# FFN weight quantisation prologue spread over the first five pipeline steps, with odd rows of both halves divided on GpSimd

A Trainium2 kernel in raw Bass, reviewed for correctness before it was run.

## The reference

~~~python
import numpy as np
import jax
import jax.numpy as jnp
def _softmax(x, axis=-1):
    return jax.nn.softmax(x, axis=axis)
def _gelu(x):
    return jax.nn.gelu(x, approximate=True)
def _silu(x):
    return jax.nn.silu(x)
def _sigmoid(x):
    return jax.nn.sigmoid(x)
def _layernorm(x, axis=-1, eps=1e-05):
    m = jnp.mean(x, axis=axis, keepdims=True)
    v = jnp.var(x, axis=axis, keepdims=True)
    return (x - m) / jnp.sqrt(v + eps)
def _scatter_add(tgt, idx, src, axis=0):
    return tgt.at[idx].add(src)
def _segment_sum(src, seg, n):
    return jax.ops.segment_sum(src, seg, n)
kernel_name = 'mk_adaln_ffn_d1_seqx_r4_39654d'
def setup_inputs(seed: int=0):
    np.random.seed(seed)
    _w = jnp.asarray
    def _rec_inputs():
        import jax
        import jax.numpy as jnp
        _rk = jax.random.key(seed)
        x = -0.000125 + 0.9999 * jax.random.normal(jax.random.fold_in(_rk, 1), (64, 64, 1024), jnp.float32)
        _lenS = 64 - jax.random.randint(jax.random.fold_in(_rk, 7), (64,), 0, max(1, 64 // 4) + 1, jnp.int32)
        _lenS2 = 64 - jax.random.randint(jax.random.fold_in(_rk, 8), (64,), 0, max(1, 64 // 4) + 1, jnp.int32)
        cond_128 = 0.0061147 + 1.02565 * jax.random.normal(jax.random.fold_in(_rk, 11), (64, 128), jnp.float32)
        fside_S_0 = -0.022604 + 0.987366 * jax.random.normal(jax.random.fold_in(_rk, 12), (64,), jnp.float32)
        return (x, cond_128, fside_S_0)
    x, cond_128, fside_S_0 = _rec_inputs()
    def _L0_cond_setup():
        import jax, jax.numpy as jnp
        import numpy as np
        from jax import lax
        N, C_IN, L = (32, 64, 1024)
        C_OUT, K, GROUPS = (64, 9, 4)
        C_DIM, PAD, STRIDE = (128, 4, 1)
        key = jax.random.key(seed)
        k1, k2, k3, k4, k5 = jax.random.split(key, 5)
        x = jax.random.normal(k1, (N, C_IN, L), dtype=jnp.float32)
        c = jax.random.normal(k2, (N, C_DIM), dtype=jnp.float32)
        weight = jax.random.normal(k3, (C_OUT, C_IN // GROUPS, K), dtype=jnp.float32)
        c_weight = jax.random.normal(k4, (C_OUT, C_DIM), dtype=jnp.float32)
        bias = jax.random.normal(k5, (C_OUT,), dtype=jnp.float32)
        return {'x': x, 'c': c, 'weight': weight, 'c_weight': c_weight, 'bias': bias}
    _L0_cond_all = _L0_cond_setup()
    _L0_cond_in = {k: v for k, v in _L0_cond_all.items() if k in ('weight', 'c_weight')}
    del _L0_cond_all
    def _L0_ffn_setup():
        import jax, jax.numpy as jnp
        import numpy as np
        def _fake_quant(x, bits, axis):
            bound = float(2 ** (bits - 1) - 1)
            absmax = jax.lax.stop_gradient(jnp.max(jnp.abs(x), axis=axis, keepdims=True))
            scale = absmax / bound
            scale = jnp.where(scale == 0.0, jnp.ones_like(scale), scale)
            s = x / scale
            clipped = jnp.clip(s, -bound, bound)
            rounded = clipped + jax.lax.stop_gradient(jnp.round(clipped) - clipped)
            return rounded * scale
        key = jax.random.key(seed)
        k1, k2, k3 = jax.random.split(key, 3)
        B, S, D, F = (4, 512, 1024, 1024)
        x = jax.random.normal(k1, (B, S, D), dtype=jnp.float32)
        kernel = jax.random.normal(k2, (D, F), dtype=jnp.float32) / np.sqrt(D)
        bias = jax.random.normal(k3, (F,), dtype=jnp.float32) * 0.01
        return {'x': x, 'kernel': kernel, 'bias': bias}
    _L0_ffn_all = _L0_ffn_setup()
    _L0_ffn_in = {k: v for k, v in _L0_ffn_all.items() if k in ('kernel', 'bias')}
    del _L0_ffn_all
    return {'x': x, 'cond_128': cond_128, 'fside_S_0': fside_S_0, 'L0_cond_weight': _L0_cond_in['weight'], 'L0_cond_c_weight': _L0_cond_in['c_weight'], 'L0_ffn_kernel': _L0_ffn_in['kernel'], 'L0_ffn_bias': _L0_ffn_in['bias']}
def reference(x, cond_128, fside_S_0, L0_cond_weight, L0_cond_c_weight, L0_ffn_kernel, L0_ffn_bias):
    import jax
    import jax.numpy as jnp
    def _L0_cond_ref(x, c, weight, c_weight, bias):
        import jax, jax.numpy as jnp
        import numpy as np
        from jax import lax
        N, C_IN, L = (32, 64, 1024)
        C_OUT, K, GROUPS = (64, 9, 4)
        C_DIM, PAD, STRIDE = (128, 4, 1)
        out = lax.conv_general_dilated(x, weight, window_strides=(STRIDE,), padding=[(PAD, PAD)], dimension_numbers=('NCH', 'OIH', 'NCH'), feature_group_count=GROUPS)
        ctx = jnp.einsum('nd,od->no', c, c_weight)
        out = out + ctx[:, :, None] + bias[None, :, None]
        return out
    def _L0_ffn_ref(x, kernel, bias):
        import jax, jax.numpy as jnp
        import numpy as np
        def _fake_quant(x, bits, axis):
            bound = float(2 ** (bits - 1) - 1)
            absmax = jax.lax.stop_gradient(jnp.max(jnp.abs(x), axis=axis, keepdims=True))
            scale = absmax / bound
            scale = jnp.where(scale == 0.0, jnp.ones_like(scale), scale)
            s = x / scale
            clipped = jnp.clip(s, -bound, bound)
            rounded = clipped + jax.lax.stop_gradient(jnp.round(clipped) - clipped)
            return rounded * scale
        xq = _fake_quant(x, bits=8, axis=-1)
        kq = _fake_quant(kernel, bits=8, axis=0)
        y = jnp.einsum('bsd,df->bsf', xq, kq)
        bq16 = _fake_quant(bias, bits=16, axis=-1)
        y = y + bq16[None, None, :]
        out = _fake_quant(y, bits=8, axis=-1)
        return out
    x = x + _L0_ffn_ref(_L0_cond_ref(x, cond_128, L0_cond_weight, L0_cond_c_weight, fside_S_0), L0_ffn_kernel, L0_ffn_bias)
    return x
_drawn_inputs = setup_inputs
def setup_inputs(seed=0):
    import zlib
    import numpy as np
    out = dict(_drawn_inputs(seed))
    spreads = {}
    factors = {'L0_ffn_bias': 52.705}
    for name, (base, spread) in spreads.items():
        noise = np.random.default_rng([zlib.crc32(name.encode()), seed]).standard_normal(out[name].shape)
        drawn = base * np.exp(spread * noise) if base else spread * noise
        out[name] = jnp.asarray(drawn.astype(out[name].dtype))
    for name, factor in factors.items():
        out[name] = (out[name] * factor).astype(out[name].dtype)
    return out
~~~

## The kernel before

This version passed the check below.

~~~python
from contextlib import ExitStack
import concourse.bass as bass
from concourse import mybir
ALU = mybir.AluOpType
ACT = mybir.ActivationFunctionType
F32 = mybir.dt.float32
F32R = mybir.dt.float32r
BF16 = mybir.dt.bfloat16
I16 = mybir.dt.int16
AX_X = mybir.AxisListType.X
P = 128
N, C, L = 64, 64, 1024
GROUPS, TAPS, C_DIM = 4, 9, 128
CG = C // GROUPS
Q = P // CG
BLOCKS = L // Q
WIN = BLOCKS + 1
PAD = TAPS // 2
TILES = N * C // P
NG = 2 * GROUPS
F = 1024
HALF = 512
PARTS = 3
CK = PARTS * TILES
TINY = 2.0 ** -126
DENSE = 4
LEVELS = DENSE + 1
SUM = DENSE + 2
STORE = SUM + 1
UNROLL = 4
RING = 4
def build(nc, xw, xr, wt, cond_t, cw_t, cond_bias, ker, bias, out):
    with ExitStack() as ctx:
        def sb(name, shape, dt):
            return ctx.enter_context(nc.sbuf_tensor(name, shape, dt))
        def ps(name, shape, dt=F32):
            return ctx.enter_context(nc.psum_tensor(name, shape, dt))
        def sem(name):
            return ctx.enter_context(nc.semaphore(name))
        ident = sb("ident", [P, P], F32)
        ident_b = sb("ident_b", [P, P], BF16)
        ones = sb("ones", [P, P], F32)
        warm = sb("warm", [P, 2], F32)
        select = sb("select", [CK, TILES], BF16)
        w_raw = sb("w_raw", [P, 2, Q, GROUPS, CG], F32)
        w_hi = sb("w_hi", [P, 2, GROUPS, Q, CG], F32R)
        w_lo = sb("w_lo", [P, 2, GROUPS, Q, CG], F32R)
        condt = sb("condt", [C_DIM, N], F32)
        cond3 = sb("cond3", [C_DIM, 2, PARTS, TILES], F32)
        cwt = sb("cwt", [C_DIM, C], F32)
        cbias = sb("cbias", [CK, C], F32)
        ctx_f = sb("ctx_f", [CK, 2, C], F32)
        ctx_rest = sb("ctx_rest", [CK, 2, 2, C], F32)
        ctx_part = sb("ctx_part", [CK, PARTS, 2, C], BF16)
        ctx3 = sb("ctx3", [CK, 2, GROUPS, Q, CG], BF16)
        k_raw = sb("k_raw", [P, Q, F], F32)
        k_max = sb("k_max", [P, F], F32)
        k_maxt = sb("k_maxt", [P, Q], F32)
        k_scale = sb("k_scale", [P, Q], F32)
        k_inv = sb("k_inv", [P, Q], F32)
        k_scale_b = sb("k_scale_b", [P, F], F32)
        k_inv_b = sb("k_inv_b", [P, F], F32)
        k_int = sb("k_int", [P, Q, HALF], I16)
        kq = sb("kq", [P, Q, F], BF16)
        b_row = sb("b_row", [P, F], F32)
        b_stat = sb("b_stat", [P, 4], F32)
        b_int = sb("b_int", [P, F], I16)
        bq = sb("bq", [P, F], F32)
        xwin = sb("xwin", [P, RING, NG * WIN], F32)
        x_hi = sb("x_hi", [P, 2, 2, GROUPS, WIN], F32R)
        x_lo = sb("x_lo", [P, 2, 2, GROUPS, WIN], F32R)
        col_max = sb("col_max", [P, 2, NG], F32)
        row_max = sb("row_max", [NG, 2, CG], F32)
        scale_s = sb("scale_s", [NG, 2, CG], F32)
        inv_s = sb("inv_s", [NG, 2, CG], F32)
        inv_q = sb("inv_q", [NG, 2, Q, CG], F32)
        scale_d = sb("scale_d", [NG, 2, NG, CG], F32)
        spread = sb("spread", [P, UNROLL, NG + 1], F32)
        a_int = sb("a_int", [P, 2, NG * BLOCKS], I16)
        a_lev = sb("a_lev", [P, 2, NG * BLOCKS], BF16)
        a_t = sb("a_t", [P, RING, Q, NG, CG], BF16)
        y = sb("y", [P, 2, F], F32)
        y_max = sb("y_max", [P, 2], F32)
        y_scale = sb("y_scale", [P, 2], F32)
        y_inv = sb("y_inv", [P, 2], F32)
        y_int = sb("y_int", [P, 2, F], I16)
        xrow = sb("xrow", [P, 2, F], F32)
        o_sb = sb("o_sb", [P, RING, F], F32)
        conv_ps = ps("conv_ps", [P, 2, 2, HALF])
        dense_ps = ps("dense_ps", [P, 2, HALF])
        small_ps = ps("small_ps", [P, HALF])
        turn_ps = ps("turn_ps", [P, NG, P], BF16)
        s = {name: sem(name) for name in (
            "cond_in", "w_in", "b_in", "ones_made", "ident_made", "ident_b_made", "warm_made",
            "select_made", "cond_made",
            "ctx_mm", "ctx_sum", "ctx_p1", "ctx_r1", "ctx_p2", "ctx_r2", "ctx_p3", "ctx_made",
            "w_hi_made", "w_made", "k_max_made", "k_turned", "k_maxt_made", "k_scale_made",
            "k_inv_made", "k_inv_spread", "k_inv_copied", "k_scale_spread", "k_scale_copied",
            "k_rounded", "k_divided", "k_rounded_act", "k_made", "b_max_made", "b_scale_made", "b_inv_made",
            "b_rounded", "b_made",
            "hi_made", "lo_made", "conv_made", "col_max_made", "col_turned", "row_max_made",
            "scale_made", "inv_made", "inv_repeated", "diag_made", "inv_spread", "inv_copied",
            "spread_copied", "a_rounded",
            "a_lev_made", "a_turned", "a_made", "dense_made", "scaled", "biased0", "biased1",
            "y_max_made", "y_scale_made", "y_inv_made", "y_rounded", "y_dequantised", "summed")}
        xwin_in = [sem(f"xwin_in{i}") for i in range(RING)]
        xrow_in = [sem(f"xrow_in{i}") for i in range(2)]
        k_in = [sem(f"k_in{i}") for i in range(2)]
        stored = [sem(f"stored{i}") for i in range(RING)]
        block = ctx.enter_context(nc.Block())
        def wait(eng, name, value):
            if isinstance(value, int) and value <= 0:
                return
            eng.wait_ge(s[name] if isinstance(name, str) else name, value)
        def steps(eng, step, first, last):
            lo = 2 * UNROLL
            hi = TILES - UNROLL
            for k in range(first, lo):
                step(k, k % UNROLL, k // UNROLL)
            with eng.Fori(lo // UNROLL, hi // UNROLL) as turn:
                for ph in range(UNROLL):
                    step(turn * UNROLL + ph, ph, turn)
            for k in range(hi, last):
                step(k, k % UNROLL, k // UNROLL)
        def there(t):
            return not isinstance(t, int) or 0 <= t < TILES
        def first_steps(k, n):
            return isinstance(k, int) and k == n
        def transfers(turn, ph, ahead, ring):
            return turn * (UNROLL // ring) + (ph + ahead) // ring + 1
        def half(h):
            return slice(h * HALF, (h + 1) * HALF)
        k_rows = ker.rearrange("(b q) f -> b q f", q=Q)
        @block.sync
        def _(sp):
            for ch in range(2):
                sp.dma_start(w_raw[:, ch].rearrange("p q g o -> p (q g o)"), wt[ch]
                             ).then_inc(s["w_in"], 16)
            sp.dma_start(xwin[:, 0, :], xw[0]).then_inc(xwin_in[0], 16)
            sp.dma_start(k_raw[:, :, half(0)], k_rows[:, :, half(0)]).then_inc(k_in[0], 16)
            sp.dma_start(xwin[:, 1, :], xw[1]).then_inc(xwin_in[1], 16)
            sp.dma_start(k_raw[:, :, half(1)], k_rows[:, :, half(1)]).then_inc(k_in[1], 16)
            for t in range(2, RING):
                sp.dma_start(xwin[:, t, :], xw[t]).then_inc(xwin_in[t], 16)
            sp.dma_start(b_row[:], bias.partition_broadcast(P)).then_inc(s["b_in"], 16)
            def step(k, ph, turn):
                if there(k + RING - 1) and not first_steps(k, 0):
                    wait(sp, "lo_made", k)
                    at = (ph + RING - 1) % RING
                    sp.dma_start(xwin[:, at, :], xw[k + RING - 1]).then_inc(xwin_in[at], 16)
                if there(k - SUM + 2):
                    wait(sp, "summed", k - SUM + 1)
                    sp.dma_start(xrow[:, ph % 2, :], xr[k - SUM + 2]
                                 ).then_inc(xrow_in[ph % 2], 16)
                if there(k - STORE):
                    wait(sp, "summed", k - STORE + 1)
                    at = (ph - STORE) % RING
                    sp.dma_start(out[k - STORE], o_sb[:, at, :]).then_inc(stored[at], 16)
            steps(sp, step, 0, TILES + STORE)
            for at in range(RING):
                sp.wait_ge(stored[at], 16 * (TILES // RING))
        @block.gpsimd
        def _(pool):
            pool.memset(ones[:], 1.0).then_inc(s["ones_made"], 1)
            pool.wait_ge(s["ones_made"], 1)
            pool.affine_select(out=ident[:], in_=ones[:], compare_op=ALU.is_equal, fill=0.0,
                               base=0, pattern=[[-1, P]], channel_multiplier=1
                               ).then_inc(s["ident_made"], 1)
            def step(k, ph, turn):
                t = k - SUM
                if there(t):
                    wait(pool, "y_dequantised", t + 1)
                    wait(pool, xrow_in[ph % 2], 16 * transfers(turn, ph, -SUM, 2))
                    o = o_sb[:, (ph - SUM) % RING, :]
                    pool.tensor_tensor(o, o, xrow[:, ph % 2, :], ALU.add).then_inc(s["summed"], 1)
                t = k + 1
                if there(t):
                    wait(pool, "hi_made", t + 1)
                    wait(pool, "conv_made", t - 1)
                    pool.tensor_tensor(x_lo[:, (ph + 1) % 2].rearrange("p n g b -> p (n g b)"),
                                       xwin[:, (ph + 1) % RING, :],
                                       x_hi[:, (ph + 1) % 2].bitcast(F32)
                                       .rearrange("p n g b -> p (n g b)"), ALU.subtract
                                       ).then_inc(s["lo_made"], 1)
                if first_steps(k, 2):
                    pool.wait_ge(s["k_inv_copied"], 2)
                    for q in range(1, Q, 2):
                        pool.tensor_tensor(k_raw[:, q, half(1)], k_raw[:, q, half(1)],
                                           k_inv_b[:, half(1)], ALU.mult
                                           ).then_inc(s["k_divided"], 1)
                t = k - DENSE
                if there(t):
                    wait(pool, "b_made", 1)
                    wait(pool, "scaled", 2 * t + 1)
                    pool.tensor_tensor(y[:, ph % 2, half(0)], y[:, ph % 2, half(0)],
                                       bq[:, half(0)], ALU.add).then_inc(s["biased0"], 1)
            steps(pool, step, -1, TILES + SUM)
        @block.scalar
        def _(act):
            act.dma_start(condt[:], cond_t).then_inc(s["cond_in"], 16)
            act.dma_start(cwt[:], cw_t).then_inc(s["cond_in"], 16)
            act.dma_start(cbias[:], cond_bias.partition_broadcast(CK)).then_inc(s["cond_in"], 16)
            act.wait_ge(s["ones_made"], 1)
            act.activation(warm[:], ones[:, 0:2], ACT.Copy, scale=ones[:, 2:3]
                           ).then_inc(s["warm_made"], 1)
            act.wait_ge(s["w_in"], 32)
            for ch in range(2):
                act.copy(w_hi[:, ch], w_raw[:, ch].rearrange("p q g o -> p g q o")
                         ).then_inc(s["w_hi_made"], 1)
            def k_copy(h):
                act.wait_ge(s["k_inv_spread"], h + 1)
                act.copy(k_inv_b[:, half(h)], dense_ps[:, h, :]).then_inc(s["k_inv_copied"], 1)
                act.wait_ge(s["k_scale_spread"], h + 1)
                act.copy(k_scale_b[:, half(h)], dense_ps[:, h, :]
                         ).then_inc(s["k_scale_copied"], 1)
            def k_cast(h):
                for q in range(Q):
                    if h == 0:
                        act.wait_ge(s["k_rounded"], q + 1)
                    elif q % 2 == 0:
                        act.wait_ge(s["k_rounded"], Q + q // 2 + 1)
                    else:
                        act.wait_ge(s["k_divided"], q // 2 + 1)
                        act.copy(k_int[:, q], k_raw[:, q, half(1)]).then_inc(s["k_rounded_act"], 1)
                        act.wait_ge(s["k_rounded_act"], q // 2 + 1)
                    act.copy(kq[:, q, half(h)], k_int[:, q]).then_inc(s["k_made"], 1)
            def bias_levels():
                act.wait_ge(s["b_inv_made"], 1)
                act.activation(b_int[:], b_row[:], ACT.Copy, scale=b_stat[:, 2:3]
                               ).then_inc(s["b_rounded"], 1)
                act.wait_ge(s["b_rounded"], 1)
                act.activation(bq[:], b_int[:], ACT.Copy, scale=b_stat[:, 1:2]
                               ).then_inc(s["b_made"], 1)
            def step(k, ph, turn):
                t, at = k - 2, ph % 2
                if there(t):
                    wait(act, "a_rounded", t + 1)
                    wait(act, "a_turned", t - 1)
                    act.copy(a_lev[:, at], a_int[:, at]).then_inc(s["a_lev_made"], 1)
                t = k + 1
                if there(t):
                    wait(act, xwin_in[(ph + 1) % RING], 16 * transfers(turn, ph, 1, RING))
                    wait(act, "conv_made", t - 1)
                    wait(act, "lo_made", t - 1)
                    act.copy(x_hi[:, (ph + 1) % 2].rearrange("p n g b -> p (n g b)"),
                             xwin[:, (ph + 1) % RING, :]).then_inc(s["hi_made"], 1)
                t = k - 2
                if there(t):
                    wait(act, "a_turned", t + 1)
                    wait(act, "dense_made", 2 * (t - RING) + 2)
                    act.copy(a_t[:, (ph - 2) % RING].rearrange("b q j o -> b j q o"),
                             turn_ps[:].rearrange("b j (q o) -> b j q o", q=Q)
                             ).then_inc(s["a_made"], 1)
                t, at = k - LEVELS, (ph - LEVELS) % 2
                if there(t):
                    wait(act, "y_dequantised", t - 1)
                    wait(act, "y_inv_made", t + 1)
                    act.activation(y_int[:, at], y[:, at, :], ACT.Copy, scale=y_inv[:, at:at + 1]
                                   ).then_inc(s["y_rounded"], 1)
                    o_at = (ph - LEVELS) % RING
                    wait(act, stored[o_at], 16 * (transfers(turn, ph, -LEVELS, RING) - 1))
                    wait(act, "y_rounded", t + 1)
                    act.activation(o_sb[:, o_at, :], y_int[:, at], ACT.Copy,
                                   scale=y_scale[:, at:at + 1]).then_inc(s["y_dequantised"], 1)
                if first_steps(k, 1):
                    k_copy(0)
                    k_cast(0)
                if first_steps(k, 2):
                    k_copy(1)
                    k_cast(1)
                    bias_levels()
            steps(act, step, -1, TILES + LEVELS)
        @block.tensor
        def _(pe):
            pe.wait_ge(s["cond_made"], 1)
            for ns in range(2):
                mm = pe.matmul(small_ps[0:CK, ns * C:(ns + 1) * C],
                               cond3[:, ns].rearrange("d p t -> d (p t)"), cwt[:],
                               start=True, stop=True)
            mm.then_inc(s["ctx_mm"], 1)
            def conv(t, at, g):
                bank, i = g // 2, g % 2
                if g == 0:
                    wait(pe, "lo_made", t + 1)
                    wait(pe, "a_rounded", t - 1)
                if i == 0:
                    for c in range(4):
                        pe.matmul(conv_ps[:, at, bank, c * BLOCKS:(c + 1) * BLOCKS],
                                  ctx3[:, c % 2, g + c // 2].rearrange("k q o -> k (q o)"),
                                  select[:, bass.ds(t, 1)].to_broadcast([CK, BLOCKS]),
                                  start=(c == 0), stop=False, skip_group_check=True)
                for ch in range(2):
                    for x, w in ((x_lo, w_hi), (x_hi, w_lo), (x_hi, w_hi)):
                        mm = pe.matmul(
                            conv_ps[:, at, bank, 2 * i * BLOCKS:2 * (i + 1) * BLOCKS]
                            .rearrange("p (n b) -> p n b", n=2),
                            w[:, ch, g].rearrange("p q o -> p (q o)"),
                            x[:, at, :, g, ch:ch + BLOCKS],
                            start=False, stop=False, skip_group_check=True)
                if g == GROUPS - 1:
                    mm.then_inc(s["conv_made"], 1)
            def turn_max(t, at):
                wait(pe, "col_max_made", t + 1)
                wait(pe, "spread_copied", t)
                pe.transpose(small_ps[0:NG, 0:P], col_max[:, at], ident[:]
                             ).then_inc(s["col_turned"], 1)
            def spread_scales(t, at):
                wait(pe, "inv_repeated", t + 1)
                pe.matmul(small_ps[:, P:P + NG], inv_q[:, at].rearrange("j q o -> j (q o)"),
                          ident[0:NG, 0:NG], start=True, stop=True)
                pe.transpose(small_ps[:, P + NG:P + 2 * NG],
                             scale_d[:, at].rearrange("j i o -> j (i o)"), ident[0:NG, 0:NG]
                             ).then_inc(s["inv_spread"], 1)
            def turn_levels(t, at):
                wait(pe, "a_lev_made", t + 1)
                wait(pe, "a_made", t)
                for j in range(NG):
                    mm = pe.transpose(turn_ps[:, j, :], a_lev[:, at, j * BLOCKS:(j + 1) * BLOCKS],
                                      ident_b[:])
                mm.then_inc(s["a_turned"], 1)
            def dense(t, at, h):
                if h == 0:
                    wait(pe, "a_made", t + 1)
                wait(pe, "scaled", 2 * t - 1 + h)
                for q in range(Q):
                    mm = pe.matmul(dense_ps[:, h, :], a_t[:, at, q].rearrange("b j o -> b (j o)"),
                                   kq[:, q, half(h)], start=(q == 0), stop=(q == Q - 1))
                mm.then_inc(s["dense_made"], 1)
            tiles_of_half = HALF // P
            def k_turn(h):
                pe.wait_ge(s["k_max_made"], h + 1)
                for j in range(tiles_of_half):
                    mm = pe.transpose(dense_ps[:, h, j * P:(j + 1) * P],
                                      k_max[:, h * HALF + j * P:h * HALF + (j + 1) * P], ident[:])
                mm.then_inc(s["k_turned"], 1)
            def k_spread(h):
                for src, ready, done in ((k_inv, "k_inv_made", "k_inv_spread"),
                                         (k_scale, "k_inv_copied", "k_scale_spread")):
                    pe.wait_ge(s[ready], h + 1)
                    for j in range(tiles_of_half):
                        f = h * tiles_of_half + j
                        mm = pe.matmul(dense_ps[:, h, j * P:(j + 1) * P],
                                       src[:, f:f + 1].to_broadcast([P, P]), ident[:],
                                       start=True, stop=True)
                    mm.then_inc(s[done], 1)
            pe.wait_ge(s["ident_b_made"], 1)
            pe.wait_ge(s["w_made"], 1)
            pe.wait_ge(s["ctx_made"], 1)
            def step(k, ph, turn):
                at, before = ph % 2, (ph - 1) % 2
                if there(k):
                    conv(k, at, 0)
                if there(k - 1):
                    turn_max(k - 1, before)
                if there(k):
                    conv(k, at, 1)
                if there(k - 2):
                    turn_levels(k - 2, at)
                if there(k):
                    conv(k, at, 2)
                    conv(k, at, 3)
                if first_steps(k, 0):
                    k_turn(0)
                if there(k - 1):
                    spread_scales(k - 1, before)
                if first_steps(k, DENSE):
                    pe.wait_ge(s["k_made"], 2 * Q)
                if there(k - DENSE):
                    dense(k - DENSE, (ph - DENSE) % RING, 0)
                    dense(k - DENSE, (ph - DENSE) % RING, 1)
                if first_steps(k, 1):
                    k_spread(0)
                    k_turn(1)
                if first_steps(k, 2):
                    k_spread(1)
            steps(pe, step, 0, TILES + DENSE)
        @block.vector
        def _(dve):
            dve.wait_ge(s["ident_made"], 1)
            dve.tensor_copy(ident_b[:], ident[:]).then_inc(s["ident_b_made"], 1)
            for part in range(PARTS):
                rows = slice(part * TILES, (part + 1) * TILES)
                dve.tensor_copy(select[rows, :], ident[rows, rows]).then_inc(s["select_made"], 1)
            dve.wait_ge(s["cond_in"], 48)
            dve.tensor_copy(cond3[:], condt[:].rearrange("d (t n) -> d n t", n=2).unsqueeze(2)
                            .to_broadcast([C_DIM, 2, PARTS, TILES])).then_inc(s["cond_made"], 1)
            dve.wait_ge(s["ctx_mm"], 1)
            dve.tensor_tensor(ctx_f[:], small_ps[0:CK, 0:2 * C].rearrange("k (n c) -> k n c", n=2),
                              cbias[:].unsqueeze(1).to_broadcast([CK, 2, C]), ALU.add
                              ).then_inc(s["ctx_sum"], 1)
            dve.wait_ge(s["ctx_sum"], 1)
            dve.tensor_copy(ctx_part[:, 0], ctx_f[:]).then_inc(s["ctx_p1"], 1)
            dve.wait_ge(s["ctx_p1"], 1)
            dve.tensor_tensor(ctx_rest[:, 0], ctx_f[:], ctx_part[:, 0], ALU.subtract
                              ).then_inc(s["ctx_r1"], 1)
            dve.wait_ge(s["ctx_r1"], 1)
            dve.tensor_copy(ctx_part[:, 1], ctx_rest[:, 0]).then_inc(s["ctx_p2"], 1)
            dve.wait_ge(s["ctx_p2"], 1)
            dve.tensor_tensor(ctx_rest[:, 1], ctx_rest[:, 0], ctx_part[:, 1], ALU.subtract
                              ).then_inc(s["ctx_r2"], 1)
            dve.wait_ge(s["ctx_r2"], 1)
            dve.tensor_copy(ctx_part[:, 2], ctx_rest[:, 1]).then_inc(s["ctx_p3"], 1)
            dve.wait_ge(s["ctx_p3"], 1)
            dve.wait_ge(s["select_made"], PARTS)
            for part in range(PARTS):
                rows = slice(part * TILES, (part + 1) * TILES)
                for ns in range(2):
                    ins = dve.tensor_copy(
                        ctx3[rows, ns], ctx_part[rows, part, ns]
                        .rearrange("k (g o) -> k g o", g=GROUPS).unsqueeze(2)
                        .to_broadcast([TILES, GROUPS, Q, CG]))
            ins.then_inc(s["ctx_made"], 1)
            dve.wait_ge(s["w_hi_made"], 2)
            for ch in range(2):
                ins = dve.tensor_tensor(w_lo[:, ch], w_raw[:, ch].rearrange("p q g o -> p g q o"),
                                        w_hi[:, ch].bitcast(F32), ALU.subtract)
            ins.then_inc(s["w_made"], 1)
            tiles_of_half = HALF // P
            def k_maxima(h):
                dve.wait_ge(k_in[h], 16)
                dve.tensor_reduce(k_max[:, half(h)],
                                  k_raw[:, :, half(h)].rearrange("p q f -> p f q"), AX_X, ALU.max,
                                  apply_absolute_value=True).then_inc(s["k_max_made"], 1)
            def k_scales(h):
                cols = slice(h * tiles_of_half, (h + 1) * tiles_of_half)
                dve.wait_ge(s["k_turned"], h + 1)
                dve.tensor_reduce(k_maxt[:, cols],
                                  dense_ps[:, h, :].rearrange("p (j b) -> p j b", b=P),
                                  AX_X, ALU.max).then_inc(s["k_maxt_made"], 1)
                dve.wait_ge(s["k_maxt_made"], h + 1)
                dve.tensor_scalar(k_scale[:, cols], k_maxt[:, cols], 1.0 / 127, TINY, ALU.mult,
                                  ALU.max).then_inc(s["k_scale_made"], 1)
                dve.wait_ge(s["k_scale_made"], h + 1)
                dve.reciprocal(k_inv[:, cols], k_scale[:, cols]).then_inc(s["k_inv_made"], 1)
            def k_round(h):
                dve.wait_ge(s["k_inv_copied"], h + 1)
                for q in range(0, Q, 1 + h):
                    if h == 1:
                        dve.wait_ge(s["k_made"], q + 1)
                    dve.tensor_tensor(k_int[:, q], k_raw[:, q, half(h)], k_inv_b[:, half(h)],
                                      ALU.mult).then_inc(s["k_rounded"], 1)
            def bias_scale():
                dve.wait_ge(s["b_in"], 16)
                dve.tensor_reduce(b_stat[:, 0:1], b_row[:], AX_X, ALU.max,
                                  apply_absolute_value=True).then_inc(s["b_max_made"], 1)
                dve.wait_ge(s["b_max_made"], 1)
                dve.tensor_scalar(b_stat[:, 1:2], b_stat[:, 0:1], 1.0 / 32767, TINY, ALU.mult,
                                  ALU.max).then_inc(s["b_scale_made"], 1)
                dve.wait_ge(s["b_scale_made"], 1)
                dve.reciprocal(b_stat[:, 2:3], b_stat[:, 1:2]).then_inc(s["b_inv_made"], 1)
            def scale_half(t, at, ring_at, h):
                wait(dve, "dense_made", 2 * t + h + 1)
                wait(dve, "y_rounded", t - 1)
                if first_steps(t, 0):
                    dve.wait_ge(s["k_scale_copied"], 2)
                dve.scalar_tensor_tensor(out=y[:, at, half(h)], in0=dense_ps[:, h, :],
                                         scalar=spread[:, ring_at, NG:NG + 1],
                                         in1=k_scale_b[:, half(h)],
                                         op0=ALU.mult, op1=ALU.mult).then_inc(s["scaled"], 1)
            def step(k, ph, turn):
                t, at = k - 1, (ph - 1) % 2
                late, late_at = k - LEVELS, (ph - LEVELS) % 2
                m = slice(late_at, late_at + 1)
                if there(t):
                    wait(dve, "conv_made", t + 1)
                    wait(dve, "col_turned", t - 1)
                    dve.tensor_reduce(col_max[:, at],
                                      conv_ps[:, at].rearrange("p n (j b) -> p (n j) b", b=BLOCKS),
                                      AX_X, ALU.max, apply_absolute_value=True
                                      ).then_inc(s["col_max_made"], 1)
                if there(late):
                    scale_half(late, late_at, (ph - LEVELS) % UNROLL, 1)
                if there(t):
                    wait(dve, "col_turned", t + 1)
                    dve.tensor_reduce(row_max[:, at],
                                      small_ps[0:NG, 0:P].rearrange("j (q o) -> j o q", q=Q),
                                      AX_X, ALU.max).then_inc(s["row_max_made"], 1)
                if there(late):
                    wait(dve, "scaled", 2 * late + 2)
                    dve.tensor_tensor(y[:, late_at, half(1)], y[:, late_at, half(1)],
                                      bq[:, half(1)], ALU.add).then_inc(s["biased1"], 1)
                if there(t):
                    wait(dve, "row_max_made", t + 1)
                    wait(dve, "diag_made", t - 1)
                    dve.tensor_scalar(scale_s[:, at], row_max[:, at], 1.0 / 127, TINY, ALU.mult,
                                      ALU.max).then_inc(s["scale_made"], 1)
                if there(t):
                    wait(dve, "scale_made", t + 1)
                    dve.reciprocal(inv_s[:, at], scale_s[:, at]).then_inc(s["inv_made"], 1)
                    wait(dve, "inv_spread", t - 1)
                    dve.tensor_tensor(scale_d[:, at],
                                      scale_s[:, at].unsqueeze(1).to_broadcast([NG, NG, CG]),
                                      ident[0:NG, 0:NG].unsqueeze(2).to_broadcast([NG, NG, CG]),
                                      ALU.mult).then_inc(s["diag_made"], 1)
                    wait(dve, "inv_made", t + 1)
                    dve.tensor_copy(inv_q[:, at], inv_s[:, at].unsqueeze(1)
                                    .to_broadcast([NG, Q, CG])).then_inc(s["inv_repeated"], 1)
                if there(late):
                    wait(dve, "biased0", late + 1)
                    wait(dve, "biased1", late + 1)
                    dve.tensor_reduce(y_max[:, m], y[:, late_at, :], AX_X, ALU.max,
                                      apply_absolute_value=True).then_inc(s["y_max_made"], 1)
                if there(t):
                    wait(dve, "inv_spread", t + 1)
                    dve.tensor_copy(spread[:, (ph - 1) % UNROLL, 0:NG], small_ps[:, P:P + NG]
                                    ).then_inc(s["inv_copied"], 1)
                    dve.tensor_reduce(spread[:, (ph - 1) % UNROLL, NG:NG + 1],
                                      small_ps[:, P + NG:P + 2 * NG], AX_X, ALU.max
                                      ).then_inc(s["spread_copied"], 1)
                if there(late):
                    wait(dve, "y_max_made", late + 1)
                    wait(dve, "y_dequantised", late - 1)
                    dve.tensor_scalar(y_scale[:, m], y_max[:, m], 1.0 / 127, TINY, ALU.mult,
                                      ALU.max).then_inc(s["y_scale_made"], 1)
                if there(t):
                    wait(dve, "inv_copied", t + 1)
                    wait(dve, "a_lev_made", t - 1)
                    dve.tensor_tensor(a_int[:, at].rearrange("p (j b) -> p j b", b=BLOCKS),
                                      conv_ps[:, at].rearrange("p n (j b) -> p (n j) b", b=BLOCKS),
                                      spread[:, (ph - 1) % UNROLL, 0:NG].unsqueeze(2)
                                      .to_broadcast([P, NG, BLOCKS]), ALU.mult
                                      ).then_inc(s["a_rounded"], 1)
                if there(late):
                    wait(dve, "y_scale_made", late + 1)
                    dve.reciprocal(y_inv[:, m], y_scale[:, m]).then_inc(s["y_inv_made"], 1)
                if there(k - DENSE):
                    scale_half(k - DENSE, (ph - DENSE) % 2, (ph - DENSE) % UNROLL, 0)
                if first_steps(k, 0):
                    k_maxima(0)
                if first_steps(k, 1):
                    k_scales(0)
                    k_maxima(1)
                    k_round(0)
                if first_steps(k, 2):
                    k_scales(1)
                    k_round(1)
                    bias_scale()
            steps(dve, step, 0, TILES + LEVELS)
def kernel(x, cond_128, fside_S_0, L0_cond_weight, L0_cond_c_weight, L0_ffn_kernel, L0_ffn_bias):
    import numpy as np
    import concourse.bacc as bacc
    from concourse.bass_utils import run_bass_kernel_spmd
    x = np.asarray(x).reshape(TILES, 2, GROUPS, CG, L)
    padded = np.pad(x, ((0, 0),) * 4 + ((PAD, PAD),))
    windows = padded.reshape(TILES, 2, GROUPS, CG, WIN, Q)[..., ::-1].transpose(0, 5, 3, 1, 2, 4)
    taps = np.asarray(L0_cond_weight).reshape(GROUPS, CG, CG, TAPS)[..., ::-1].transpose(2, 3, 0, 1)
    taps = np.pad(taps.reshape(CG, TAPS, C), ((0, 0), (Q - 1, Q - 1), (0, 0)))
    toeplitz = np.stack([np.stack([taps[:, Q * (1 - ch) + u:Q * (1 - ch) + u + Q]
                                   for u in range(Q)]) for ch in range(2)])
    arrays = {
        "x_windows": windows.reshape(TILES, P, NG * WIN),
        "x_rows": x.transpose(0, 2, 1, 3, 4).reshape(TILES, P, L),
        "taps": toeplitz.reshape(2, P, Q * C),
        "cond_t": np.asarray(cond_128).T,
        "c_weight_t": np.asarray(L0_cond_c_weight).T,
        "cond_bias": np.asarray(fside_S_0),
        "ffn_kernel": np.asarray(L0_ffn_kernel),
        "ffn_bias": np.asarray(L0_ffn_bias),
    }
    arrays = {k: np.ascontiguousarray(v) for k, v in arrays.items()}
    nc = bacc.Bacc("TRN2", target_bir_lowering=False, num_devices=1)
    args = [nc.dram_tensor(k, v.shape, mybir.dt.from_np(v.dtype), kind="ExternalInput").ap()
            for k, v in arrays.items()]
    out = nc.dram_tensor("out", (TILES, P, F), F32, kind="ExternalOutput").ap()
    build(nc, *args, out)
    got = run_bass_kernel_spmd(nc, [arrays], core_ids=[0]).results[0]["out"]
    return np.ascontiguousarray(got.reshape(TILES, GROUPS, 2, CG, F).transpose(0, 2, 1, 3, 4)
                                ).reshape(N, C, F)
~~~

## The change

The prologue that fake-quantises the FFN kernel is cut into smaller pieces and distributed over steps 0 to 4 of the pipeline, so that no engine stalls for long while the first tiles pass through convolution and levels. For both column halves, GpSimd now divides the odd `q` rows in place and ScalarE rounds and casts them. VectorE rounds the even rows. TensorE spreads the inverse and the scale in separate steps, and starts the first dense half as soon as that half of `kq` is ready.

~~~diff
--- before.py
+++ after.py
@@ -95,10 +95,10 @@
             "select_made", "cond_made",
             "ctx_mm", "ctx_sum", "ctx_p1", "ctx_r1", "ctx_p2", "ctx_r2", "ctx_p3", "ctx_made",
             "w_hi_made", "w_made", "k_max_made", "k_turned", "k_maxt_made", "k_scale_made",
             "k_inv_made", "k_inv_spread", "k_inv_copied", "k_scale_spread", "k_scale_copied",
-            "k_rounded", "k_divided", "k_rounded_act", "k_made", "b_max_made", "b_scale_made", "b_inv_made",
-            "b_rounded", "b_made",
+            "k_rounded", "k_divided", "k_rounded_act", "k_made", "b_max_made", "b_scale_made",
+            "b_inv_made", "b_rounded", "b_made",
             "hi_made", "lo_made", "conv_made", "col_max_made", "col_turned", "row_max_made",
             "scale_made", "inv_made", "inv_repeated", "diag_made", "inv_spread", "inv_copied",
             "spread_copied", "a_rounded",
             "a_lev_made", "a_turned", "a_made", "dense_made", "scaled", "biased0", "biased1",
@@ -165,8 +165,13 @@
             pool.wait_ge(s["ones_made"], 1)
             pool.affine_select(out=ident[:], in_=ones[:], compare_op=ALU.is_equal, fill=0.0,
                                base=0, pattern=[[-1, P]], channel_multiplier=1
                                ).then_inc(s["ident_made"], 1)
+            def k_divide(h):
+                pool.wait_ge(s["k_inv_copied"], h + 1)
+                for q in range(1, Q, 2):
+                    pool.tensor_tensor(k_raw[:, q, half(h)], k_raw[:, q, half(h)],
+                                       k_inv_b[:, half(h)], ALU.mult).then_inc(s["k_divided"], 1)
             def step(k, ph, turn):
                 t = k - SUM
                 if there(t):
                     wait(pool, "y_dequantised", t + 1)
@@ -181,14 +186,12 @@
                                        xwin[:, (ph + 1) % RING, :],
                                        x_hi[:, (ph + 1) % 2].bitcast(F32)
                                        .rearrange("p n g b -> p (n g b)"), ALU.subtract
                                        ).then_inc(s["lo_made"], 1)
-                if first_steps(k, 2):
-                    pool.wait_ge(s["k_inv_copied"], 2)
-                    for q in range(1, Q, 2):
-                        pool.tensor_tensor(k_raw[:, q, half(1)], k_raw[:, q, half(1)],
-                                           k_inv_b[:, half(1)], ALU.mult
-                                           ).then_inc(s["k_divided"], 1)
+                if first_steps(k, 1):
+                    k_divide(0)
+                if first_steps(k, 3):
+                    k_divide(1)
                 t = k - DENSE
                 if there(t):
                     wait(pool, "b_made", 1)
                     wait(pool, "scaled", 2 * t + 1)
@@ -206,25 +209,26 @@
             act.wait_ge(s["w_in"], 32)
             for ch in range(2):
                 act.copy(w_hi[:, ch], w_raw[:, ch].rearrange("p q g o -> p g q o")
                          ).then_inc(s["w_hi_made"], 1)
-            def k_copy(h):
+            def k_inv_copy(h):
                 act.wait_ge(s["k_inv_spread"], h + 1)
                 act.copy(k_inv_b[:, half(h)], dense_ps[:, h, :]).then_inc(s["k_inv_copied"], 1)
+            def k_scale_copy(h):
                 act.wait_ge(s["k_scale_spread"], h + 1)
                 act.copy(k_scale_b[:, half(h)], dense_ps[:, h, :]
                          ).then_inc(s["k_scale_copied"], 1)
-            def k_cast(h):
-                for q in range(Q):
-                    if h == 0:
-                        act.wait_ge(s["k_rounded"], q + 1)
-                    elif q % 2 == 0:
-                        act.wait_ge(s["k_rounded"], Q + q // 2 + 1)
-                    else:
-                        act.wait_ge(s["k_divided"], q // 2 + 1)
-                        act.copy(k_int[:, q], k_raw[:, q, half(1)]).then_inc(s["k_rounded_act"], 1)
-                        act.wait_ge(s["k_rounded_act"], q // 2 + 1)
+            def k_cast_odd(h):
+                for i in range(Q // 2):
+                    q = 2 * i + 1
+                    act.wait_ge(s["k_divided"], h * Q // 2 + i + 1)
+                    act.copy(k_int[:, q], k_raw[:, q, half(h)]).then_inc(s["k_rounded_act"], 1)
+                    act.wait_ge(s["k_rounded_act"], h * Q // 2 + i + 1)
                     act.copy(kq[:, q, half(h)], k_int[:, q]).then_inc(s["k_made"], 1)
+            def k_cast_even(h):
+                for i in range(Q // 2):
+                    act.wait_ge(s["k_rounded"], h * Q // 2 + i + 1)
+                    act.copy(kq[:, 2 * i, half(h)], k_int[:, 2 * i]).then_inc(s["k_made"], 1)
             def bias_levels():
                 act.wait_ge(s["b_inv_made"], 1)
                 act.activation(b_int[:], b_row[:], ACT.Copy, scale=b_stat[:, 2:3]
                                ).then_inc(s["b_rounded"], 1)
@@ -262,13 +266,19 @@
                     wait(act, "y_rounded", t + 1)
                     act.activation(o_sb[:, o_at, :], y_int[:, at], ACT.Copy,
                                    scale=y_scale[:, at:at + 1]).then_inc(s["y_dequantised"], 1)
                 if first_steps(k, 1):
-                    k_copy(0)
-                    k_cast(0)
+                    k_inv_copy(0)
                 if first_steps(k, 2):
-                    k_copy(1)
-                    k_cast(1)
+                    k_scale_copy(0)
+                    k_cast_odd(0)
+                if first_steps(k, 3):
+                    k_inv_copy(1)
+                    k_cast_even(0)
+                if first_steps(k, 4):
+                    k_scale_copy(1)
+                    k_cast_even(1)
+                    k_cast_odd(1)
                     bias_levels()
             steps(act, step, -1, TILES + LEVELS)
         @block.tensor
         def _(pe):
@@ -332,18 +342,21 @@
                 for j in range(tiles_of_half):
                     mm = pe.transpose(dense_ps[:, h, j * P:(j + 1) * P],
                                       k_max[:, h * HALF + j * P:h * HALF + (j + 1) * P], ident[:])
                 mm.then_inc(s["k_turned"], 1)
-            def k_spread(h):
-                for src, ready, done in ((k_inv, "k_inv_made", "k_inv_spread"),
-                                         (k_scale, "k_inv_copied", "k_scale_spread")):
-                    pe.wait_ge(s[ready], h + 1)
-                    for j in range(tiles_of_half):
-                        f = h * tiles_of_half + j
-                        mm = pe.matmul(dense_ps[:, h, j * P:(j + 1) * P],
-                                       src[:, f:f + 1].to_broadcast([P, P]), ident[:],
-                                       start=True, stop=True)
-                    mm.then_inc(s[done], 1)
+            def k_spread(h, src, done):
+                for j in range(tiles_of_half):
+                    f = h * tiles_of_half + j
+                    mm = pe.matmul(dense_ps[:, h, j * P:(j + 1) * P],
+                                   src[:, f:f + 1].to_broadcast([P, P]), ident[:],
+                                   start=True, stop=True)
+                mm.then_inc(s[done], 1)
+            def k_spread_inv(h):
+                pe.wait_ge(s["k_inv_made"], h + 1)
+                k_spread(h, k_inv, "k_inv_spread")
+            def k_spread_scale(h):
+                pe.wait_ge(s["k_inv_copied"], h + 1)
+                k_spread(h, k_scale, "k_scale_spread")
             pe.wait_ge(s["ident_b_made"], 1)
             pe.wait_ge(s["w_made"], 1)
             pe.wait_ge(s["ctx_made"], 1)
             def step(k, ph, turn):
@@ -360,20 +373,25 @@
                     conv(k, at, 2)
                     conv(k, at, 3)
                 if first_steps(k, 0):
                     k_turn(0)
+                if first_steps(k, 2):
+                    k_spread_scale(0)
+                    k_turn(1)
+                if first_steps(k, 3):
+                    k_spread_inv(1)
                 if there(k - 1):
                     spread_scales(k - 1, before)
+                if first_steps(k, 1):
+                    k_spread_inv(0)
                 if first_steps(k, DENSE):
-                    pe.wait_ge(s["k_made"], 2 * Q)
+                    k_spread_scale(1)
+                    pe.wait_ge(s["k_made"], Q)
                 if there(k - DENSE):
                     dense(k - DENSE, (ph - DENSE) % RING, 0)
+                    if first_steps(k, DENSE):
+                        pe.wait_ge(s["k_made"], 2 * Q)
                     dense(k - DENSE, (ph - DENSE) % RING, 1)
-                if first_steps(k, 1):
-                    k_spread(0)
-                    k_turn(1)
-                if first_steps(k, 2):
-                    k_spread(1)
             steps(pe, step, 0, TILES + DENSE)
         @block.vector
         def _(dve):
             dve.wait_ge(s["ident_made"], 1)
@@ -433,13 +451,14 @@
                 dve.wait_ge(s["k_scale_made"], h + 1)
                 dve.reciprocal(k_inv[:, cols], k_scale[:, cols]).then_inc(s["k_inv_made"], 1)
             def k_round(h):
                 dve.wait_ge(s["k_inv_copied"], h + 1)
-                for q in range(0, Q, 1 + h):
+                for i in range(Q // 2):
                     if h == 1:
-                        dve.wait_ge(s["k_made"], q + 1)
-                    dve.tensor_tensor(k_int[:, q], k_raw[:, q, half(h)], k_inv_b[:, half(h)],
-                                      ALU.mult).then_inc(s["k_rounded"], 1)
+                        dve.wait_ge(s["k_made"], Q // 2 + i + 1)
+                    dve.tensor_tensor(k_int[:, 2 * i], k_raw[:, 2 * i, half(h)],
+                                      k_inv_b[:, half(h)], ALU.mult
+                                      ).then_inc(s["k_rounded"], 1)
             def bias_scale():
                 dve.wait_ge(s["b_in"], 16)
                 dve.tensor_reduce(b_stat[:, 0:1], b_row[:], AX_X, ALU.max,
                                   apply_absolute_value=True).then_inc(s["b_max_made"], 1)
@@ -476,8 +495,10 @@
                                       small_ps[0:NG, 0:P].rearrange("j (q o) -> j o q", q=Q),
                                       AX_X, ALU.max).then_inc(s["row_max_made"], 1)
                 if there(late):
                     wait(dve, "scaled", 2 * late + 2)
+                    if first_steps(late, 0):
+                        dve.wait_ge(s["b_made"], 1)
                     dve.tensor_tensor(y[:, late_at, half(1)], y[:, late_at, half(1)],
                                       bq[:, half(1)], ALU.add).then_inc(s["biased1"], 1)
                 if there(t):
                     wait(dve, "row_max_made", t + 1)
@@ -526,14 +547,15 @@
                 if there(k - DENSE):
                     scale_half(k - DENSE, (ph - DENSE) % 2, (ph - DENSE) % UNROLL, 0)
                 if first_steps(k, 0):
                     k_maxima(0)
+                    k_scales(0)
                 if first_steps(k, 1):
-                    k_scales(0)
                     k_maxima(1)
-                    k_round(0)
                 if first_steps(k, 2):
                     k_scales(1)
+                    k_round(0)
+                if first_steps(k, 3):
                     k_round(1)
                     bias_scale()
             steps(dve, step, 0, TILES + LEVELS)
 def kernel(x, cond_128, fside_S_0, L0_cond_weight, L0_cond_c_weight, L0_ffn_kernel, L0_ffn_bias):
~~~

## The check

The check is the build for the chip, then a run in the instruction-level simulator with its race detector on. The run must end, and the outputs must be finite and agree with the reference within bounds. The ways it can end:

A. it passes
B. a data race: two accesses to the same memory (SBUF, PSUM or DRAM) that nothing orders, a PSUM bank conflict among them
C. a semaphore race: a wait that different increments can meet, or an increment or clear that is not ordered with a wait and can change what the wait sees
D. deadlock or hang: instructions wait on each other for ever, whether the build finds the cycle, the simulator stops, or the run times out
E. NaN or inf turns up in an output or on the way
F. wrong values: finite, but they differ from the reference by more than the check allows
G. a read of memory that was never written or still holds another tile's data, or an access out of bounds
H. the build refuses the kernel: no space, an operand or instruction that the hardware rules do not allow, or a check of the builder such as low-precision accumulation
I. the chip stops the program with an error

## The review, before the run

The riskiest area is `dense_ps`, which serves as scratch for the prologue and then as the dense accumulator.

**Bank h=0**
- PE `k_turn(0)` (k=0) writes it, and DVE `k_scales(0)` reads it after `k_turned` 1.
- PE `k_spread_inv(0)` (k=1) rewrites it after `k_inv_made` 1, which follows that read.
- ACT `k_inv_copy(0)` reads it, then PE `k_spread_scale(0)` (k=2) rewrites it after `k_inv_copied` 1.
- ACT `k_scale_copy(0)` reads it before its casts, so `pe.wait_ge(s["k_made"], Q)` covers that read before `dense(0,0)`.

**Bank h=1**
- The same chain runs at PE k=2, 3 and 4.
- `dense(0,1)` sits behind `k_made` 2*Q, which is posted after `k_scale_copy(1)`. No accumulation group is open across any of this.

**Semaphore counts**
- `k_made` is raised by ACT alone: odd(0) gives 1–4, even(0) 5–8, even(1) 9–12, odd(1) 13–16. So 8 means all of half 0 and 16 means everything.
- `k_rounded` (DVE), `k_divided` (Pool) and `k_rounded_act` (ACT) each run 1–4 and then 5–8. The waits use `h * Q // 2 + i + 1`, which is 1–4 and 5–8.

**Buffer `k_int`**
- Even rows: `k_round(1)` waits for `k_made` `Q // 2 + i + 1`, i.e. 5+i. That is exactly the cast that read row 2i in half 0.
- Odd rows are now touched by ACT only. Its write then read is fenced by `k_rounded_act`. The later rewrite follows ACT's own read, as the passing version already did.

**Buffer `k_raw`**
- Pool's in-place write to odd rows follows `k_inv_copied` h+1. That descends from `k_max_made` through `k_turned`, `k_inv_made` and `k_inv_spread`, so the maxima have been read.
- `k_maxima(1)` can overlap `k_divide(0)`, but they touch different column halves. The earlier version already overlapped such interleaved ranges, with the half-1 DMA running beside `k_maxima(0)`.

**Buffer `bq`**
- `bias_levels` moves to ACT k=4, after `x_hi(5)`. The old indirect ordering towards DVE through `hi_made` and `lo_made` is therefore lost.
- The new `if first_steps(late, 0): dve.wait_ge(s["b_made"], 1)` replaces it at k=5, a static step. Pool keeps its own `b_made` wait.

**`k_scale_b`:** both t=0 `scale_half` calls wait for `k_scale_copied` 2.

**Deadlock, step by step**
- k=0: DVE waits for `k_turned` 1. PE needs only `lo_made` 1 and `k_max_made` 1, which are already posted or independent of that wait.
- k=1: PE posts `k_inv_spread` 1 after `spread_scales(0)`. ACT then copies, and Pool divides after `x_lo(2)`.
- k=2: PE `k_spread_scale(0)` and `k_turn(1)` need ACT k=1 and the end of DVE k=1. Both precede DVE's k=2 need for `inv_spread` 2. ACT's odd casts need only Pool k=1.
- k=3: `k_spread_inv(1)` needs DVE k=2. ACT posts `k_inv_copied` 2, then even casts from rounds made in DVE k=2. DVE `k_round(1)` consumes those casts, and nothing ACT waits on there comes after that round.
- k=4: `spread_scales(3)` needs `inv_repeated` 4, which DVE reaches with no tile in the late stage. PE's wait for `k_made` 16 needs DVE k=3, Pool k=3 and ACT k=4. ACT k=4 needs `k_scale_spread` 2, issued earlier in PE's stream. `bias_levels` needs DVE k=3.
- k=5: DVE needs `dense_made` 2 and `b_made` 1, both from k=4 work.

All special steps lie below the dynamic loop's start at 8, so `first_steps` sees integers. The steady-state ring logic is unchanged.

**Numerics:** half-0 odd rows now take the fp32 product followed by ACT conversion to int16. Half-1 odd rows already used that path.

The place deserving least trust is the early `dense(0,0)` on `k_made` 8. It rests on ACT running both half-0 casts, odd and even, in steps 2 and 3, before any cast of half 1, and that order holds.

Chances: A 91%, B 3%, C 1%, D 2%, E 0.5%, F 1%, G 0.5%, H 0.5%, I 0.5%.

Forecast: A

## The result

The version passed the check.

## An earlier try

An earlier version of this change failed with a data race:

~~~text
RaceCondition: Single-core race (core 0)
READ(bq) without proper synchronization with prior op WRITE(bq) which is Activation instruction #48, but this READ is only synchronized with Activation instructions through #46.
Prior Instruction I-544 : ACT Activation wait:S[b_rounded]>=1 out=[dt.float32@bq_set:[[1024, 128], [1, 1024]]] in=[dt.int16@b_int_set:[[1024, 128], [1, 1024]], 0, dt.float32@b_stat_set+1:[[4, 128], [1, 1]], 0] func=ActivationFunctionType.Copy  update:S[b_made]++1
Current Instruction I-2159 : DVE TensorTensor wait:S[scaled]>=2 out=[dt.float32@y_set+512:[[2048, 128], [1, 512]]] in=[dt.float32@y_set+512:[[2048, 128], [1, 512]], dt.float32@bq_set+512:[[1024, 128], [1, 512]]] op=AluOpType.add  update:S[biased1]++1
~~~

From that version to this one:

~~~diff
--- before.py
+++ after.py
@@ -496,6 +496,8 @@
                                       AX_X, ALU.max).then_inc(s["row_max_made"], 1)
                 if there(late):
                     wait(dve, "scaled", 2 * late + 2)
+                    if first_steps(late, 0):
+                        dve.wait_ge(s["b_made"], 1)
                     dve.tensor_tensor(y[:, late_at, half(1)], y[:, late_at, half(1)],
                                       bq[:, half(1)], ALU.add).then_inc(s["biased1"], 1)
                 if there(t):
~~~

## Why

**The bias levels `bq`.** The earlier try decides this place.
- The change moves `bias_levels()` from ACT step 2 to the end of ACT step 4. DVE first reads `bq` in its step 5, where `late = k - LEVELS` is 0.
- In the version before the change, no direct wait was needed. At DVE step 5, `wait(dve, "conv_made", t + 1)` reaches 5. That needs `lo_made` 5 and so `hi_made` 5, which ACT posts in step 3, after `bias_levels()` in step 2.
- After the move, that chain still ends in ACT step 3, before the write. The other chain runs from `scaled` 2 through `dense_made` 2 to `k_made` 16. It stops at the last `kq` cast, and in ACT step 4 the two instructions of `bias_levels()` still follow it.
- The race message says the same: the write is Activation instruction #48, and the read is synchronized only through #46. The wait `S[scaled]>=2` fixes `late` at 0.
- Pool's own `wait(pool, "b_made", 1)` does not help. DVE waits on `biased0` only later in the step, before `y_max`.
- The printed difference from the failing try is only `if first_steps(late, 0):` with `dve.wait_ge(s["b_made"], 1)`, and with it the check passes. One wait suffices: `bq` is written once and DVE runs in order.
- The wait closes no cycle. ACT step 4 needs `b_inv_made` from DVE step 3, which lies earlier in DVE code.

**`k_int`, even rows.** DVE overwrites row 2i for half 1 after `dve.wait_ge(s["k_made"], Q // 2 + i + 1)`, which is 5 to 8. ACT posts 1 to 4 from `k_cast_odd(0)` and 5 to 8 from `k_cast_even(0)`, so 5+i is the cast that read row 2i. The old value, `q + 1`, would be 1, 3, 5, 7. In the new cast order the first two are met by odd-row casts, so row 0 could be overwritten before ACT read it (not run).

**`kq` before the first dense half.** `pe.wait_ge(s["k_made"], Q)` means all of half 0 because ACT is the sole poster and runs odd(0) and even(0) before any cast of half 1. With a half-1 cast placed before half 0 ended, the count 8 would cover an unfinished half (not run).

**`dense_ps` as scratch.** Each bank goes through transpose, inverse and scale, then becomes the accumulator.
- The inverse waits for `k_inv_made`, which follows DVE's read of the transpose.
- The scale waits for `k_inv_copied`, which is ACT's read of the inverse.
- ACT's copy of the scale precedes the last casts counted by each `k_made` wait, so it also precedes that bank's dense matmuls.

**Progress.**
- In PE step 3, `k_spread_inv(1)` stands before `spread_scales(2)`. The latter needs `inv_repeated` 3 from DVE step 3, and `k_spread_inv(1)` needs only DVE step 2.
- DVE `k_round(1)` comes at the end of step 3. It needs casts that ACT makes from rounds of DVE step 2.
- In PE step 4, `spread_scales(3)` needs DVE step 4 up to `inv_repeated` 4. DVE has no late tile there.

**Numerics.** Odd rows of half 0 now take the Pool product and an ACT conversion, the path that odd rows of half 1 used in the passing version.

**Not settled.** Only the `bq` wait was shown missing in a run. The other orders rest on the code and on one passing run. Whether the new schedule is faster is not shown.

## On a chip

The pass leaves open whether ScalarE and VectorE round fp32 to int16 on a chip as the simulator does, now that more rows convert on ScalarE; nothing shown settles that. PSUM page of the Trainium skill: two engines in one bank and quadrant at once raise an error on the chip, so the `dense_ps` hand-offs must hold there too; by the code each is ordered by a semaphore.

## The review in hindsight

The forecast was right. The deciding step was the `bq` entry: it saw that `bias_levels` now follows `x_hi(5)` on ACT, that the indirect order through `hi_made` and `lo_made` is gone, and that the new `b_made` wait at k=5 replaces it. The earlier try without that wait raced on exactly this buffer.

The count of `k_made` as 1–4, 5–8, 9–12 and 13–16 also did real work, because it settles both `k_round(1)` and `dense(0,0)`.

The ranking is open to question. The review called the early `dense(0,0)` the place deserving least trust, while the earlier try shows that the `bq` read was one wait away from failing; no run tested `dense(0,0)` in that way. It also did not follow the remaining chain, `scaled` to `dense_made` to `k_made` 16, which stops just short of the `bq` write.

## What to carry to other kernels

When a producer moves later in its engine's stream, list every reader on other engines and find the last producer instruction each reader is ordered after. An order that came for free through another buffer's semaphores can end a few instructions too early. A wait held by one consumer engine does not cover a second consumer that reads before it meets the first. When work is reordered behind one counting semaphore, recount what each wait value now stands for.
